# Pacing of the table gathers on the GpSimd queue in the edge passes b, c and d

A Trainium2 kernel in raw Bass, reviewed for correctness before it was run.

## The reference

~~~python
import numpy as np
import jax
import jax.numpy as jnp
def _softmax(x, axis=-1):
    return jax.nn.softmax(x, axis=axis)
def _gelu(x):
    return jax.nn.gelu(x, approximate=True)
def _silu(x):
    return jax.nn.silu(x)
def _sigmoid(x):
    return jax.nn.sigmoid(x)
def _layernorm(x, axis=-1, eps=1e-05):
    m = jnp.mean(x, axis=axis, keepdims=True)
    v = jnp.var(x, axis=axis, keepdims=True)
    return (x - m) / jnp.sqrt(v + eps)
def _scatter_add(tgt, idx, src, axis=0):
    return tgt.at[idx].add(src)
def _segment_sum(src, seg, n):
    return jax.ops.segment_sum(src, seg, n)
kernel_name = 'mk_gnn_resnorm_d4_gnn_r8_adf535'
def setup_inputs(seed: int=0):
    np.random.seed(seed)
    _w = jnp.asarray
    def _rec_inputs():
        import jax
        import jax.numpy as jnp
        _gk = jax.random.key(seed)
        x = -0.000202 + 1 * jax.random.normal(jax.random.fold_in(_gk, 1), (12500, 64), jnp.float32)
        src = jax.random.randint(jax.random.fold_in(_gk, 2), (400000,), 0, 12500, jnp.int32)
        dst = jnp.minimum((12500 * jax.random.uniform(jax.random.fold_in(_gk, 3), (400000,)) ** 2.0).astype(jnp.int32), 99999)
        _o = jnp.argsort(dst, stable=True)
        src = src[_o]
        dst = dst[_o]
        edge_attr_64 = 0.000189758 + 1.00013 * jax.random.normal(jax.random.fold_in(_gk, 13), (400000, 64), jnp.float32)
        edge_type_8 = jax.random.randint(jax.random.fold_in(_gk, 15), (400000,), 0, 8, jnp.int32)
        node_type_4 = jax.random.randint(jax.random.fold_in(_gk, 16), (12500,), 0, 4, jnp.int32)
        return (x, src, dst, edge_attr_64, edge_type_8, node_type_4)
    x, src, dst, edge_attr_64, edge_type_8, node_type_4 = _rec_inputs()
    def _L0_gnn_setup():
        import jax, jax.numpy as jnp
        import numpy as np
        N_NODES = 12500
        N_EDGES = 200000
        IN_CH = 64
        OUT_CH = 64
        key = jax.random.key(seed)
        ks = jax.random.split(key, 6)
        x = jax.random.normal(ks[0], (N_NODES, IN_CH), dtype=jnp.float32)
        edge_index = jax.random.randint(ks[1], (2, N_EDGES), 0, N_NODES, dtype=jnp.int64)
        W1 = jax.random.normal(ks[2], (2 * IN_CH, OUT_CH), dtype=jnp.float32) * (1.0 / np.sqrt(2 * IN_CH))
        b1 = jnp.zeros((OUT_CH,), dtype=jnp.float32)
        W2 = jax.random.normal(ks[3], (OUT_CH, OUT_CH), dtype=jnp.float32) * (1.0 / np.sqrt(OUT_CH))
        b2 = jnp.zeros((OUT_CH,), dtype=jnp.float32)
        return {'x': x, 'edge_index': edge_index, 'W1': W1, 'b1': b1, 'W2': W2, 'b2': b2}
    _L0_gnn_all = _L0_gnn_setup()
    _L0_gnn_in = {k: v for k, v in _L0_gnn_all.items() if k in ('W1', 'b1', 'W2', 'b2')}
    del _L0_gnn_all
    def _L1_gnn_setup():
        import jax, jax.numpy as jnp
        import numpy as np
        N_NODES = 6250
        N_EDGES = 100000
        N_GRAPHS = 128
        D = 64
        key = jax.random.key(seed)
        ks = jax.random.split(key, 8)
        x = jax.random.normal(ks[0], (N_NODES, D), dtype=jnp.float32)
        edge_index = jax.random.randint(ks[1], (2, N_EDGES), 0, N_NODES, dtype=jnp.int64)
        edge_attr = jax.random.normal(ks[2], (N_EDGES, D), dtype=jnp.float32)
        u = jax.random.normal(ks[3], (N_GRAPHS, D), dtype=jnp.float32)
        batch = jnp.sort(jax.random.randint(ks[4], (N_NODES,), 0, N_GRAPHS, dtype=jnp.int64))
        W1 = jax.random.normal(ks[5], (3 * D, D), dtype=jnp.float32) * (1.0 / np.sqrt(3 * D))
        b1 = jnp.zeros((D,), dtype=jnp.float32)
        W2 = jax.random.normal(ks[6], (D, D), dtype=jnp.float32) * (1.0 / np.sqrt(D))
        b2 = jnp.zeros((D,), dtype=jnp.float32)
        return {'x': x, 'edge_index': edge_index, 'edge_attr': edge_attr, 'u': u, 'batch': batch, 'W1': W1, 'b1': b1, 'W2': W2, 'b2': b2}
    _L1_gnn_all = _L1_gnn_setup()
    _L1_gnn_in = {k: v for k, v in _L1_gnn_all.items() if k in ('u', 'W1', 'b1', 'W2', 'b2')}
    del _L1_gnn_all
    def _L2_gnn_setup():
        import jax, jax.numpy as jnp
        import numpy as np
        N_NODES = 12500
        N_EDGES = 125000
        D_IN = 64
        D_OUT = 64
        GROUPS = 3
        key = jax.random.key(seed)
        ks = jax.random.split(key, 7)
        feature = jax.random.normal(ks[0], (N_NODES, D_IN), dtype=jnp.float32)
        src = jax.random.randint(ks[1], (N_EDGES,), 0, N_NODES)
        dst = jax.random.randint(ks[2], (N_EDGES,), 0, N_NODES)
        W_gc = jax.random.normal(ks[3], (D_IN, GROUPS), dtype=jnp.float32)
        b_gc = jax.random.normal(ks[4], (1, GROUPS), dtype=jnp.float32)
        W_lin = jax.random.normal(ks[5], (D_OUT, D_IN), dtype=jnp.float32) * (1.0 / np.sqrt(D_IN))
        b_lin = jax.random.normal(ks[6], (D_OUT,), dtype=jnp.float32) * 0.01
        return {'feature': feature, 'src': src, 'dst': dst, 'W_gc': W_gc, 'b_gc': b_gc, 'W_lin': W_lin, 'b_lin': b_lin}
    _L2_gnn_all = _L2_gnn_setup()
    _L2_gnn_in = {k: v for k, v in _L2_gnn_all.items() if k in ('W_gc', 'b_gc', 'W_lin', 'b_lin')}
    del _L2_gnn_all
    def _L3_gnn_setup():
        import jax, jax.numpy as jnp
        import numpy as np
        N, E = (5000, 80000)
        IN, H, HS = (64, 4, 16)
        NT, ET = (4, 8)
        def typed_linear(x, W, types):
            out = jnp.zeros((x.shape[0], W.shape[-1]), x.dtype)
            for t in range(W.shape[0]):
                out = out + jnp.where((types == t)[:, None], x @ W[t], 0.0)
            return out
        def typed_head_linear(z, W, types):
            out = jnp.zeros_like(z)
            for t in range(W.shape[1]):
                out = out + jnp.where((types == t)[:, None, None], jnp.einsum('ehd,hdo->eho', z, W[:, t]), 0.0)
            return out
        key = jax.random.key(seed)
        ks = jax.random.split(key, 12)
        x = jax.random.normal(ks[0], (N, IN), jnp.float32)
        ntype = jax.random.randint(ks[1], (N,), 0, NT)
        etype = jax.random.randint(ks[2], (E,), 0, ET)
        src = jax.random.randint(ks[3], (E,), 0, N)
        dst = jax.random.randint(ks[4], (E,), 0, N)
        s_in = 1.0 / np.sqrt(IN).astype(np.float32)
        s_hs = 1.0 / np.sqrt(HS).astype(np.float32)
        s_m = 1.0 / np.sqrt(H * HS).astype(np.float32)
        Wk = jax.random.normal(ks[5], (NT, IN, H * HS), jnp.float32) * s_in
        Wq = jax.random.normal(ks[6], (NT, IN, H * HS), jnp.float32) * s_in
        Wv = jax.random.normal(ks[7], (NT, IN, H * HS), jnp.float32) * s_in
        Wa = jax.random.normal(ks[8], (NT, H * HS, H * HS), jnp.float32) * s_m
        rel_att = jax.random.normal(ks[9], (H, ET, HS, HS), jnp.float32) * s_hs
        rel_msg = jax.random.normal(ks[10], (H, ET, HS, HS), jnp.float32) * s_hs
        rel_pri = jnp.ones((H, ET), jnp.float32)
        return {'x': x, 'ntype': ntype, 'etype': etype, 'src': src, 'dst': dst, 'Wk': Wk, 'Wq': Wq, 'Wv': Wv, 'Wa': Wa, 'rel_att': rel_att, 'rel_msg': rel_msg, 'rel_pri': rel_pri}
    _L3_gnn_all = _L3_gnn_setup()
    _L3_gnn_in = {k: v for k, v in _L3_gnn_all.items() if k in ('Wk', 'Wq', 'Wv', 'Wa', 'rel_att', 'rel_msg', 'rel_pri')}
    del _L3_gnn_all
    return {'x': x, 'src': src, 'dst': dst, 'edge_attr_64': edge_attr_64, 'edge_type_8': edge_type_8, 'node_type_4': node_type_4, 'L0_gnn_W1': _L0_gnn_in['W1'], 'L0_gnn_b1': _L0_gnn_in['b1'], 'L0_gnn_W2': _L0_gnn_in['W2'], 'L0_gnn_b2': _L0_gnn_in['b2'], 'L1_gnn_u': _L1_gnn_in['u'], 'L1_gnn_W1': _L1_gnn_in['W1'], 'L1_gnn_b1': _L1_gnn_in['b1'], 'L1_gnn_W2': _L1_gnn_in['W2'], 'L1_gnn_b2': _L1_gnn_in['b2'], 'L2_gnn_W_gc': _L2_gnn_in['W_gc'], 'L2_gnn_b_gc': _L2_gnn_in['b_gc'], 'L2_gnn_W_lin': _L2_gnn_in['W_lin'], 'L2_gnn_b_lin': _L2_gnn_in['b_lin'], 'L3_gnn_Wk': _L3_gnn_in['Wk'], 'L3_gnn_Wq': _L3_gnn_in['Wq'], 'L3_gnn_Wv': _L3_gnn_in['Wv'], 'L3_gnn_Wa': _L3_gnn_in['Wa'], 'L3_gnn_rel_att': _L3_gnn_in['rel_att'], 'L3_gnn_rel_msg': _L3_gnn_in['rel_msg'], 'L3_gnn_rel_pri': _L3_gnn_in['rel_pri']}
def reference(x, src, dst, edge_attr_64, edge_type_8, node_type_4, L0_gnn_W1, L0_gnn_b1, L0_gnn_W2, L0_gnn_b2, L1_gnn_u, L1_gnn_W1, L1_gnn_b1, L1_gnn_W2, L1_gnn_b2, L2_gnn_W_gc, L2_gnn_b_gc, L2_gnn_W_lin, L2_gnn_b_lin, L3_gnn_Wk, L3_gnn_Wq, L3_gnn_Wv, L3_gnn_Wa, L3_gnn_rel_att, L3_gnn_rel_msg, L3_gnn_rel_pri):
    import jax
    import jax.numpy as jnp
    def _L0_gnn_ref(x, edge_index, W1, b1, W2, b2):
        import jax, jax.numpy as jnp
        import numpy as np
        N_NODES = 12500
        N_EDGES = 200000
        IN_CH = 64
        OUT_CH = 64
        src = edge_index[0]
        dst = edge_index[1]
        x_i = x[dst]
        x_j = x[src]
        edge_features = jnp.concatenate([x_i, x_j - x_i], axis=-1)
        h = jax.nn.relu(edge_features @ W1 + b1)
        edge_messages = h @ W2 + b2
        out = jax.ops.segment_max(edge_messages, dst, num_segments=x.shape[0])
        return jnp.where(jnp.isfinite(out), out, jnp.zeros_like(out))
    def _L1_gnn_ref(x, edge_index, edge_attr, u, batch, W1, b1, W2, b2):
        import jax, jax.numpy as jnp
        import numpy as np
        N_NODES = 6250
        N_EDGES = 100000
        N_GRAPHS = 128
        D = 64
        n_nodes = x.shape[0]
        src = edge_index[0]
        sums = jax.ops.segment_sum(edge_attr, src, num_segments=n_nodes)
        cnt = jax.ops.segment_sum(jnp.ones((edge_attr.shape[0],), edge_attr.dtype), src, num_segments=n_nodes)
        v_e = sums / jnp.maximum(cnt, 1.0)[:, None]
        comb = jnp.concatenate([x, v_e, u[batch]], axis=1)
        h = jax.nn.relu(comb @ W1 + b1)
        out = jax.nn.relu(h @ W2 + b2)
        return out
    def _L2_gnn_ref(feature, src, dst, W_gc, b_gc, W_lin, b_lin):
        import jax, jax.numpy as jnp
        import numpy as np
        N_NODES = 12500
        N_EDGES = 125000
        D_IN = 64
        D_OUT = 64
        GROUPS = 3
        N = feature.shape[0]
        msg_sum = jax.ops.segment_sum(feature[src], dst, num_segments=N)
        deg = jax.ops.segment_sum(jnp.ones_like(src, dtype=feature.dtype), dst, num_segments=N)
        h = jnp.where(deg[:, None] > 0, msg_sum / jnp.maximum(deg, 1.0)[:, None], 0.0)
        ge = jax.nn.relu(h @ W_gc + b_gc)
        top = jnp.max(ge, axis=-1, keepdims=True)
        mask = (ge == top).astype(h.dtype)
        h = h * jnp.sum(mask, axis=-1, keepdims=True)
        return h @ W_lin.T + b_lin
    def _L3_gnn_ref(x, ntype, etype, src, dst, Wk, Wq, Wv, Wa, rel_att, rel_msg, rel_pri):
        import jax, jax.numpy as jnp
        import numpy as np
        N, E = (5000, 80000)
        IN, H, HS = (64, 4, 16)
        NT, ET = (4, 8)
        def typed_linear(x, W, types):
            out = jnp.zeros((x.shape[0], W.shape[-1]), x.dtype)
            for t in range(W.shape[0]):
                out = out + jnp.where((types == t)[:, None], x @ W[t], 0.0)
            return out
        def typed_head_linear(z, W, types):
            out = jnp.zeros_like(z)
            for t in range(W.shape[1]):
                out = out + jnp.where((types == t)[:, None, None], jnp.einsum('ehd,hdo->eho', z, W[:, t]), 0.0)
            return out
        n = x.shape[0]
        h_heads, hs = (rel_att.shape[0], rel_att.shape[-1])
        sqrt_d = jnp.asarray(np.sqrt(hs), x.dtype)
        k = typed_linear(x, Wk, ntype).reshape(n, h_heads, hs)
        q = typed_linear(x, Wq, ntype).reshape(n, h_heads, hs)
        v = typed_linear(x, Wv, ntype).reshape(n, h_heads, hs)
        ke, qe, ve = (k[src], q[dst], v[src])
        kw = typed_head_linear(ke, rel_att, etype)
        qw = typed_head_linear(qe, rel_att, etype)
        a = (kw * qw).sum(-1) * rel_pri[:, etype].T / sqrt_d
        m = typed_head_linear(ve, rel_msg, etype)
        amax = jax.ops.segment_max(a, dst, num_segments=n)
        ex = jnp.exp(a - amax[dst])
        denom = jax.ops.segment_sum(ex, dst, num_segments=n)
        alpha = ex / denom[dst]
        h = jax.ops.segment_sum(m * alpha[:, :, None], dst, num_segments=n)
        h = h.reshape(n, h_heads * hs)
        return typed_linear(h, Wa, ntype)
    edge_index = jnp.stack([src, dst])
    batch0 = jnp.zeros((12500,), jnp.int32)
    x = _layernorm(x + _L0_gnn_ref(x, edge_index, L0_gnn_W1, L0_gnn_b1, L0_gnn_W2, L0_gnn_b2), axis=-1)
    x = _layernorm(x + _L1_gnn_ref(x, edge_index, edge_attr_64, L1_gnn_u, batch0, L1_gnn_W1, L1_gnn_b1, L1_gnn_W2, L1_gnn_b2), axis=-1)
    x = _layernorm(x + _L2_gnn_ref(x, src, dst, L2_gnn_W_gc, L2_gnn_b_gc, L2_gnn_W_lin, L2_gnn_b_lin), axis=-1)
    x = _layernorm(x + _L3_gnn_ref(x, node_type_4, edge_type_8, src, dst, L3_gnn_Wk, L3_gnn_Wq, L3_gnn_Wv, L3_gnn_Wa, L3_gnn_rel_att, L3_gnn_rel_msg, L3_gnn_rel_pri), axis=-1)
    return x
_drawn_inputs = setup_inputs
def setup_inputs(seed=0):
    import zlib
    import numpy as np
    out = dict(_drawn_inputs(seed))
    spreads = {'L0_gnn_b1': (0.0, 0.1),
     'L0_gnn_b2': (0.0, 0.1),
     'L1_gnn_b1': (0.0, 0.1),
     'L1_gnn_b2': (0.0, 0.1),
     'L3_gnn_rel_pri': (1.0, 0.2)}
    factors = {'L2_gnn_W_gc': 8.0, 'L2_gnn_b_lin': 4.533}
    for name, (base, spread) in spreads.items():
        noise = np.random.default_rng([zlib.crc32(name.encode()), seed]).standard_normal(out[name].shape)
        drawn = base * np.exp(spread * noise) if base else spread * noise
        out[name] = jnp.asarray(drawn.astype(out[name].dtype))
    for name, factor in factors.items():
        out[name] = (out[name] * factor).astype(out[name].dtype)
    return out
~~~

## The kernel before

This version passed the check below.

Parts that the change does not touch are left out, as marked.

~~~python
from contextlib import ExitStack
import concourse.bass as bass
from concourse import mybir
P = 128
SUB = 5
KS = 5
COLS = SUB * KS
F = 64
NB = 7
H, HD, ET, NTY = 4, 16, 8, 4
HR = HD + 1
ROW3 = H * (HR + 1)
AGW = F + 1
LN_EPS = 1e-5
FAR = 1.0e30
SKIP = 1.0e6
F32 = mybir.dt.float32
BF16 = mybir.dt.bfloat16
I32 = mybir.dt.int32
U8 = mybir.dt.uint8
ALU = mybir.AluOpType
ACT = mybir.ActivationFunctionType
AX = mybir.AxisListType.X
# ... lines 24 to 36 left out
def gnn_program(nc, x, src, dst, attr, etype, ntype, w, out):
    N, E = x.shape[0], src.shape[0]
    J = E // P
    CL = J // SUB
    T = J // COLS
    NG = T * KS
    NC = P * SUB
    NT = -(-N // P)
    NP = NT * P
    NBAT = NT // NB
    LAST = N - (NT - 1) * P
    assert E == P * SUB * CL and T * KS == CL and T % 2 == 1 and NT % NB == 0 and NBAT % 2 == 0 and NBAT >= 4
    AGR = NP + P
    def scratch(name, shape, dt=F32):
        return nc.dram_tensor(name, shape, dt, kind="Internal").ap()
# ... lines 52 to 68 left out
    with ExitStack() as ctx, ExitStack() as ctx_a, ExitStack() as ctx_e, ExitStack() as ctx_l:
        def sb(name, shape, dt=F32, stack=ctx):
            return stack.enter_context(nc.sbuf_tensor(name, shape, dt))
        def sem(name):
            return ctx.enter_context(nc.semaphore(name))
        pair = [ctx.enter_context(nc.psum_tensor(f"pair{i}", [P, 1024], F32)) for i in range(2)]
        bank = [ctx.enter_context(nc.psum_tensor(f"bank{i}", [P, 512], F32)) for i in range(4)]
# ... lines 76 to 125 left out
        A = ctx_a
# ... lines 127 to 140 left out
        L = ctx_l
# ... lines 142 to 175 left out
        EDG = ctx_e
# ... lines 177 to 218 left out
        d_t1, d_q, d_pr, d_ar, d_mp, d_m, d_dm, d_ex, d_wm, d_ta, d_acc, d_st = [
            sem("d_" + n) for n in ("keep", "side", "prod", "score", "open", "max", "diff", "exp", "wmsg",
                                    "decay", "acc", "staged")]
        g_in = {c: [sem(f"{c}_gat{i}") for i in range(KS)] for c in "bcd"}
        e_in = {c: [sem(f"{c}_side_in{i}") for i in range(2)] for c in "bd"}
        r_out = {c: [sem(f"{c}_run_out{i}") for i in range(2)] for c in "bcd"}
# ... lines 225 to 240 left out
        ZR = 9
        AFL = AGR // P * AGW
        AGG_Z = 16 * SUB * -(-AFL // (COLS * F))
# ... lines 244 to 270 left out
            hs = slice(h * HD, (h + 1) * HD)
            loads.append((rat[hs, :, hs], w["L3_rel_att_T"][h]))
            loads.append((w_rel[F + h * HD:F + (h + 1) * HD, :, F + h * HD:F + (h + 1) * HD],
                          w["L3_gnn_rel_msg"][h].rearrange("e d o -> d e o")))
        loads.append((pri[:], w["L3_gnn_rel_pri"].rearrange("(a h) e -> a h e", a=1).partition_broadcast(F)
                      .rearrange("p a h e -> p (a h) e")))
        W_IN = 16 * len(loads)
        block = ctx.enter_context(nc.Block())
        @block.sync
        def _(sp):
            ids = lambda v: v.rearrange("(p s i) -> p s i", p=P, s=SUB)
            sp.dma_start(dst_i[:], ids(dst)).then_inc(ids_in, 16)
            sp.wait_ge(zeroed, ZR)
            sp.dma_start(src_i[:, :, 0:CL], ids(src)).then_inc(ids_in, 16)
            sp.dma_start(t_idx[:, :, 0:CL], ids(etype)).then_inc(ids_in, 16)
            sp.dma_start(x_sb[:, 0:NT - 1, :], node_tiles(x[0:N - LAST, :])).then_inc(x_in, 16)
            sp.dma_start(x_sb[0:LAST, NT - 1, :], x[N - LAST:N, :]).then_inc(x_in, 16)
            with nc.allow_non_contiguous_dma("small index rows"):
                sp.dma_start(nt_i[:, 0:NT - 1], ntype[0:N - LAST].rearrange("(t p) -> p t", p=P)).then_inc(x_in, 16)
                sp.dma_start(nt_i[0:LAST, NT - 1:NT], ntype[N - LAST:N].rearrange("(p a) -> p a", a=1)).then_inc(x_in, 16)
                dv = dst.rearrange("(q i) -> q i", i=CL)
                sp.dma_start(joins_i[0:1, 0, :], dv[:, 0:1].rearrange("q a -> a q")).then_inc(oob_in, 16)
                sp.dma_start(joins_i[0:1, 1, :], dv[:, CL - 1:CL].rearrange("q a -> a q")).then_inc(oob_in, 16)
            with nc.allow_non_contiguous_dma("weights"):
                for d, s in loads:
                    sp.dma_start(d, s).then_inc(w_in, 16)
            for r in range(SUB):
                flat = agg_d[r].rearrange("(p a) f -> p (a f)", p=P)
                for o in range(0, flat.shape[1], COLS * F):
                    n = min(COLS * F, flat.shape[1] - o)
                    sp.dma_start(flat[:, o:o + n], zeros[:, 0:n]).then_inc(agg_z, 16)
            with loop(sp, 0, NBAT - 1, 2) as b:
                for i in range(2):
                    sp.wait_ge(l_b, b + (i + 1))
                    sp.dma_start(node_tiles(tab_b)[:, bass.ds((b + i) * NB, NB), :], bst[i][:]).then_inc(l_out[i], 16)
            sp.wait_ge(l_a, NBAT + 1)
            sp.dma_start(node_tiles(tab_a), side[:]).then_inc(l_ao, 16)
            def load_attr(t, tp, first):
                if not first:
                    sp.wait_ge(a_red, t * KS - KS + 1)
                sp.dma_start(at[tp][:].rearrange("p s k f -> p s (k f)"),
                             chains(attr)[:, :, bass.ds(t * (KS * F), KS * F)]).then_inc(a_ld[tp], 16)
            each_iteration(sp, load_attr)
            def first_out(n):
                sp.wait_ge(fr, 16 * SUB * (n + 1))
                sp.dma_start(chains(starts_d)[:, :, 0:F], first_rows[:]).then_inc(fr_w, 16)
                sp.wait_ge(fr_w, 16 * (n + 1))
            sp.wait_ge(scat, 16 * NT)
            first_out(0)
            def edge_io(c, side_done, run_done, run_d, width, with_side):
                def load(t, tp):
                    sp.dma_start(edge0[tp][:].rearrange("p s k f -> p s (k f)"),
                                 chains(starts_d)[:, :, bass.ds(t * (KS * F), KS * F)]).then_inc(e_in[c][tp], 16)
                def store(t, tp):
                    sp.dma_start(chains(run_d)[:, :, bass.ds(t * (KS * width), KS * width)],
                                 run_view(tp, width).rearrange("p s k f -> p s (k f)")).then_inc(r_out[c][tp], 16)
                def body(t, tp):
                    if with_side:
                        sp.wait_ge(side_done, t * KS)
                        load(t + 1, 1 - tp)
                    sp.wait_ge(run_done, t * KS)
                    store(t - 1, 1 - tp)
                if with_side:
                    load(0, 0)
                    load(1, 1)
                with loop(sp, 1, T - 3, 2) as t:
                    body(t, 1)
                    body(t + 1, 0)
                body(T - 2, 1)
                sp.wait_ge(run_done, (T - 1) * KS)
                store(T - 2, 1)
                sp.wait_ge(run_done, T * KS)
                store(T - 1, 0)
                for tp in range(2):
                    sp.wait_ge(r_out[c][tp], 16 + 16 * ((T + 1 - tp) // 2))
            def carry_out(n, car, width):
                sp.wait_ge(k_row, n + 1)
                sp.dma_start(car[0:NC, :].rearrange("(c p) f -> p c f", p=P), full[:, :, 0:width]).then_inc(k_out, 16)
                sp.dma_start(car[NC:NC + 1, :], neutral[0:1, 0:width]).then_inc(k_out, 16)
            edge_io("b", b_a, b_s, run0, F, True)
            carry_out(0, car0, F)
            def agg_in(b, bp):
                for r in range(SUB):
                    sp.dma_start(ac[bp][:, r, :, :], node_tiles(agg_d[r][0:NP, :])[:, bass.ds(b * NB, NB), :]
                                 ).then_inc(n_ac[bp], 16)
            def table_out(c, b, table):
                sp.wait_ge(n_use[c], b + 1)
                sp.dma_start(node_tiles(table)[:, bass.ds(b * NB, NB), :], x_sb[:, bass.ds(b * NB, NB), :]
                             ).then_inc(n_out[c], 16)
            for r in range(SUB):
                sp.wait_ge(a_sc[r], 16 * NG)
            agg_in(0, 0)
            agg_in(1, 1)
            with loop(sp, 0, NBAT - 3, 2) as b:
                for i in range(2):
                    table_out("1", b + i, tab_x2)
                    agg_in(b + i + 2, i)
            for b in range(NBAT - 2, NBAT):
                table_out("1", b, tab_x2)
            edge_io("c", None, c_s, run2, F, False)
            carry_out(1, car2, F)
            t_rows = tab_t.rearrange("(t p e) f -> p t (e f)", p=P, e=ET)
            with loop(sp, 0, NT - 1, 2) as n:
                for i in range(2):
                    sp.wait_ge(ta3, n * 2 + (2 * i + 4))
                    sp.dma_start(t_rows[:, bass.ds(n + i, 1), :], trow[i][:].rearrange("p e f -> p (e f)").unsqueeze(1)
                                 ).then_inc(t_o[i], 16)
            sp.wait_ge(tq, NT)
            sp.dma_start(node_tiles(tab_q), side[:]).then_inc(n_out["2"], 16)
            sp.wait_ge(scat, 2 * 16 * NT)
            first_out(1)
            edge_io("d", d_q, d_acc, run3, ROW3, True)
            carry_out(2, car3, ROW3)
            sp.wait_ge(n_use["3"], NBAT)
            sp.dma_start(node_tiles(out[0:N - LAST, :]), x_sb[:, 0:NT - 1, :]).then_inc(o_out, 16)
            sp.dma_start(out[N - LAST:N, :], x_sb[0:LAST, NT - 1, :]).then_inc(o_out, 16)
            sp.wait_ge(o_out, 32)
        @block.gpsimd
        def _(pool):
            pool.memset(ident[:], 0.0).then_inc(cst_p, 1)
            pool.memset(upper[:], 1.0).then_inc(cst_p, 1)
            pool.iota(iota_i[:], [[1, P]], base=0, channel_multiplier=0).then_inc(cst_p, 1)
            pool.iota(spare_i[:], [[0, 1]], base=NP, channel_multiplier=1).then_inc(cst_p, 1)
            pool.wait_ge(cst_p, 4)
            pool.affine_select(out=ident[:], in_=ident[:], compare_op=ALU.not_equal, fill=1.0, base=0,
                               pattern=[[-1, P]], channel_multiplier=1).then_inc(cst_p, 1)
            pool.affine_select(out=upper[:], in_=upper[:], compare_op=ALU.is_ge, fill=0.0, base=-1,
                               pattern=[[1, P]], channel_multiplier=-1).then_inc(cst_p, 1)
            pool.wait_ge(agg_z, AGG_Z)
            def scatter_add(t, tp, first):
                for k in range(KS):
                    n = t * KS + k
                    pool.wait_ge(a_row, n + 1)
                    pool.nop(nofuse=True)
                    pool.wait_ge(a_idx, n + 1)
                    pool.nop(nofuse=True)
                    for r in range(SUB):
                        if not (first and k == 0):
                            pool.wait_ge(a_sc[r], n * 16)
                            pool.nop(nofuse=True)
                        pool.indirect_dma_start(
                            agg_d[r], rows(agg_d[r], ag_idx[:, k, r:r + 1]), sums[:, k, r, :], None,
                            bounds_check=AGR - 1, oob_is_err=True, compute_op=ALU.add).then_inc(a_sc[r], 16)
            each_iteration(pool, scatter_add)
            def to_starts(n, table, table_ready, ready):
                pool.wait_ge(table_ready, ready)
                pool.wait_ge(a_done, 1)
                pool.wait_ge(e0_z, 16 * T)
                if n:
                    pool.wait_ge(fr_w, 16)
                    for tp in range(2):
                        pool.wait_ge(e_in["b"][tp], 16 * ((T + 1 - tp) // 2))
                for i in range(SUB):
                    pool.indirect_dma_start(first_rows[:, i, :], None, table, rows(table, first_i[:, i:i + 1])
                                            ).then_inc(fr, 16)
                for t in range(NT):
                    pool.indirect_dma_start(starts_d, rows(starts_d, start_x[:, t:t + 1]), side[:, t, :], None,
                                            bounds_check=E - 1, oob_is_err=False).then_inc(scat, 16)
            to_starts(0, tab_a, l_ao, 16)
            for i in range(2):
                pool.wait_ge(l_out[i], 16 + 8 * NBAT)
            def gathers(c, table, width, staged, per, used):
                def body(t, tp, first):
                    pool.wait_ge(staged, (t + 1) * per)
                    pool.nop(nofuse=True)
                    for k in range(KS):
                        if not first:
                            pool.wait_ge(used, t * KS + (k - KS + 1))
                            pool.nop(nofuse=True)
                        for s in range(SUB):
                            pool.indirect_dma_start(gat[:, k, s, 0:width], None, table,
                                                    rows(table, gi[tp][:, s, k:k + 1])).then_inc(g_in[c][k], 16)
                each_iteration(pool, body)
            def node_rows(c, run_d, car, width, n):
                def batch(b, bp):
                    pool.wait_ge(n_st[c], b * 2 + 2)
                    pool.nop(nofuse=True)
                    for i in range(NB):
                        pool.indirect_dma_start(r1[bp][:, i, 0:width], None, run_d,
                                                rows(run_d, est[bp][:, i:i + 1])).then_inc(n_r[c][bp], 16)
                        pool.indirect_dma_start(r2[bp][:, i, 0:width], None, car,
                                                rows(car, cst[bp][:, i:i + 1])).then_inc(n_r[c][bp], 16)
                tag = {"1": "b", "2": "c", "3": "d"}[c]
                for tp in range(2):
                    pool.wait_ge(r_out[tag][tp], 16 + 16 * ((T + 1 - tp) // 2))
                pool.wait_ge(k_out, 32 * (n + 1))
                batch(0, 0)
                batch(1, 1)
                with loop(pool, 2, NBAT - 1, 2) as b:
                    for i in range(2):
                        pool.wait_ge(n_use[c], b + (i - 1))
                        pool.nop(nofuse=True)
                        batch(b + i, i)
            gathers("b", tab_b, F, b_st, 3, b_u)
            node_rows("1", run0, car0, F, 0)
            pool.wait_ge(n_out["1"], 16 * NBAT)
            gathers("c", tab_x2, F, c_st, 2, c_s)
            node_rows("2", run2, car2, F, 1)
            to_starts(1, tab_q, n_out["2"], 16)
            for i in range(2):
                pool.wait_ge(t_o[i], 16 + 8 * NT)
            gathers("d", tab_t, 2 * F, d_st, 3, d_wm)
            node_rows("3", run3, car3, ROW3, 2)
        @block.scalar
        def _(act):
            act.wait_ge(zeroed, ZR)
            act.wait_ge(x_in, 64)
            def stage_x(b):
                act.activation(xst[:], x_sb[:, bass.ds(b * NB, NB), :], ACT.Copy).then_inc(l_st, 1)
            stage_x(0)
            with loop(act, 0, NBAT - 1, 2) as b0:
                for i in range(2):
                    b = b0 + i
                    act.wait_ge(l_tr, b + 1)
                    stage_x(b + 1)
                    act.activation(xTs[i][:, 0:4, :], pair[0][0:F, 0:512].rearrange("p (c n) -> p c n", c=4),
                                   ACT.Copy).then_inc(l_ev, 1)
                    act.activation(xTs[i][:, 4:NB, :], pair[0][0:F, 512:512 + (NB - 4) * P]
                                   .rearrange("p (c n) -> p c n", n=P), ACT.Copy).then_inc(l_ev, 1)
                    act.wait_ge(l_mm, b + 1)
                    act.wait_ge(l_out[i], b * 8 + (16 if i == 0 else 8))
                    act.activation(bst[i][:], pair[1][:, 0:NB * P].rearrange("p (c n) -> p c n", n=P)[:, :, F:2 * F],
                                   ACT.Copy).then_inc(l_b, 1)
            def stage_a(t, tp):
                cs = bass.ds(t * KS, KS)
                act.activation(st_hi[tp][:], s_hi[:, :, cs], ACT.Copy, scale=float(P)).then_inc(a_st, 1)
                act.activation(st_lo[tp][:], s_lo[:, :, cs], ACT.Copy).then_inc(a_st, 1)
                act.activation(st_dh[tp][:], d_hi[:, :, cs], ACT.Copy).then_inc(a_st, 1)
                act.activation(st_dl[tp][:], d_lo[:, :, cs], ACT.Copy).then_inc(a_st, 1)
                act.activation(st_s[tp][:], src_i[:, :, cs], ACT.Copy).then_inc(a_st, 1)
                act.activation(st_d[tp][:], src_i[:, :, cs], ACT.Identity, bias=spare[:, 0:1], scale=-1.0
                               ).then_inc(a_st, 1)
            act.wait_ge(prep, 1)
            stage_a(0, 0)
            def phase_a(t, tp, first):
                act.dma_start(starts_d.rearrange("(p j) f -> p (j f)", p=P)[:, bass.ds(t * (COLS * F), COLS * F)],
                              zeros[:]).then_inc(e0_z, 16)
                for k in range(KS):
                    n = t * KS + k
                    act.wait_ge(a_eq, n + 1)
                    if not (first and k < 2):
                        act.wait_ge(a_red, n - 1)
                    act.activation(same_bf[(tp + k) % 2][:], same[(tp + k) % 2][:], ACT.Copy).then_inc(a_sb, 1)
                    act.wait_ge(a_red, n + 1)
                    if not first:
                        for r in range(SUB):
                            act.wait_ge(a_sc[r], n * 16 - 16 * (KS - 1))
                    act.activation(sums[:, k, :, :],
                                   bank[(tp + k) % 2][:, 0:SUB * AGW].rearrange("p (c f) -> p c f", c=SUB),
                                   ACT.Copy).then_inc(a_row, 1)
                    if k == 2:
                        if not first:
                            act.wait_ge(a_idx, t * KS)
                        stage_a(t + 1, 1 - tp)
            each_iteration(act, phase_a)
            def stage(c, st, index, t, tp, with_pen):
                cs = bass.ds(t * KS, KS)
                act.activation(gi[tp][:], index[:, :, cs], ACT.Copy).then_inc(st, 1)
                act.activation(ct[tp][:], cont[:, :, cs], ACT.Copy).then_inc(st, 1)
                if with_pen:
                    act.activation(pn[tp][:], cont[:, :, cs], ACT.Copy, bias=-FAR, scale=FAR).then_inc(st, 1)
            act.wait_ge(a_done, 1)
            stage("b", b_st, src_i, 0, 0, True)
            def phase_b(t, tp, first):
                for k in range(KS):
                    n = t * KS + k
                    act.wait_ge(b_tr, n + 1)
                    if not (first and k < 2):
                        act.wait_ge(b_msg, n - 1)
                    q = (tp + k) % 2
                    act.activation(hT[q][:, 0:2, :], bank[q][:, 0:256].rearrange("p (c n) -> p c n", c=2),
                                   ACT.Relu).then_inc(b_h, 1)
                    act.activation(hT[q][0:F, 2, :], bank[q][0:F, 256:384], ACT.Relu).then_inc(b_h, 1)
                    if k == 2:
                        if not first:
                            act.wait_ge(b_s, t * KS)
                        stage("b", b_st, src_i, t + 1, 1 - tp, True)
            each_iteration(act, phase_b)
            def stage_nodes(c, b, bp):
                act.activation(est[bp][:], end_x[:, bass.ds(b * NB, NB)], ACT.Copy).then_inc(n_st[c], 1)
                act.activation(cst[bp][:], car_x[:, bass.ds(b * NB, NB)], ACT.Copy).then_inc(n_st[c], 1)
            def root(c, b, i):
                act.wait_ge(n_s[c], b)
                act.activation(sm[:, 2, :], sm[:, 1, :], ACT.Sqrt, bias=eps_c[:, 0:1], scale=1.0 / F
                               ).then_inc(n_a2[c], 1)
            def node_loop(c, body):
                stage_nodes(c, 0, 0)
                stage_nodes(c, 1, 1)
                with loop(act, 0, NBAT - 1, 2) as b:
                    for i in range(2):
                        body(b + i)
                        act.wait_ge(n_r[c][i], b * (16 * NB) + 32 * NB)
                        stage_nodes(c, b + (i + 2), i)
            def stage1(b):
                root("1", b * 2 + 1, 0)
                act.wait_ge(n_m["1"], b * 3 + 1)
                act.activation(cT[:, 0:4, :], pair[0][:, 0:512].rearrange("p (c n) -> p c n", c=4),
                               ACT.Copy).then_inc(n_a2["1"], 1)
                act.activation(cT[:, 4:NB, :], pair[0][:, 512:NB * P].rearrange("p (c n) -> p c n", n=P),
                               ACT.Copy).then_inc(n_a2["1"], 1)
                act.wait_ge(n_m["1"], b * 3 + 2)
                act.activation(hTn[:, 0:4, :], pair[1][0:F, 0:512].rearrange("p (c n) -> p c n", c=4),
                               ACT.Relu, bias=c_1[:, 0:1]).then_inc(n_a2["1"], 1)
                act.activation(hTn[:, 4:NB, :], pair[1][0:F, 512:NB * P].rearrange("p (c n) -> p c n", n=P),
                               ACT.Relu, bias=c_1[:, 0:1]).then_inc(n_a2["1"], 1)
                root("1", b * 2 + 2, 1)
            node_loop("1", stage1)
            act.wait_ge(n_use["1"], NBAT)
            stage("c", c_st, src_i, 0, 0, False)
            def phase_c(t, tp, first):
                if not first:
                    act.wait_ge(c_s, t * KS)
                stage("c", c_st, src_i, t + 1, 1 - tp, False)
            each_iteration(act, phase_c)
            def stage2(b):
                act.wait_ge(n_m["2"], b * 2 + 1)
                act.activation(cT[0:F, 0:4, :], pair[0][0:F, 0:512].rearrange("p (c n) -> p c n", c=4),
                               ACT.Copy).then_inc(n_a2["2"], 1)
                act.activation(cT[0:F, 4:NB, :], pair[0][0:F, 512:NB * P].rearrange("p (c n) -> p c n", n=P),
                               ACT.Copy).then_inc(n_a2["2"], 1)
                root("2", b + 1, 0)
            node_loop("2", stage2)
            def evac_xm(n, i):
                act.wait_ge(tp1, n + 1)
                act.activation(xmT[i][:], bank[i][:, 0:2 * P].rearrange("p (a n) -> p a n", a=2), ACT.Copy
                               ).then_inc(ta1, 1)
            def evac_kv(n, i):
                act.wait_ge(tp2, n + 1)
                act.activation(kvT[i][:], pair[0][:, 0:P], ACT.Copy).then_inc(ta2, 1)
            evac_xm(0, 0)
            evac_kv(0, 0)
            with loop(act, 0, NT - 1, 2) as n:
                for i in range(2):
                    evac_xm(n + (i + 1), 1 - i)
                    evac_kv(n + (i + 1), 1 - i)
                    act.wait_ge(tp4, n + (i + 1))
                    act.wait_ge(t_o[i], n * 8 + 16)
                    for hb in range(2):
                        act.activation(trow[i][:, 4 * hb:4 * hb + 4, :],
                                       pair[1][:, 512 * hb:512 * hb + 512].rearrange("p (e f) -> p e f", e=4),
                                       ACT.Copy).then_inc(ta3, 1)
            stage("d", d_st, t_idx, 0, 0, True)
            def phase_d(t, tp, first):
                for k in range(KS):
                    n = t * KS + k
                    q = (tp + k) % 2
                    act.wait_ge(d_dm, n * 2 + 2)
                    if not (first and k < 2):
                        act.wait_ge(d_acc, n - 1)
                    act.activation(al[q][:], dm[q][:, 0, :, :], ACT.Exp).then_inc(d_ex, 1)
                    act.activation(wm[q][:, :, :, HD], dm[q][:, 1, :, :], ACT.Exp).then_inc(d_ex, 1)
                    if k == 2:
                        if not first:
                            act.wait_ge(d_acc, t * KS)
                        stage("d", d_st, t_idx, t + 1, 1 - tp, True)
# ... lines 626 to 639 left out
        def _(pe):
            def transposes(dst_pair, source, m):
                pe.nop(nofuse=True)
                for i in range(NB):
                    last = pe.transpose(dst_pair[0:m, i * P:(i + 1) * P], source[:, i, 0:m], ident[:])
# ... lines 645 to 673 left out
            def rank_rows(t, tp, k, first):
                q = (tp + k) % 2
                n = t * KS + k
                if not (first and k < 2):
                    pe.wait_ge(a_eq, n - 1)
                for s in range(SUB):
# ... lines 680 to 685 left out
            def reduce_cols(t, tp, k, early, first_ever):
# ... lines 687 to 692 left out
                pe.wait_ge(a_sb, n + 1)
                if not early:
                    pe.wait_ge(a_row, n - 1)
                if not first_ever:
                    pe.wait_ge(a_tt, n)
                for s in range(SUB):
# ... lines 699 to 706 left out
            def phase_a(t, tp, first):
                pe.wait_ge(a_st, t * 6 + 6)
                for k in range(KS):
                    rank_rows(t, tp, k, first)
                    if k:
                        reduce_cols(t, tp, k - 1, first and k - 1 < 2, first and k == 1)
                reduce_cols(t, tp, KS - 1, False, False)
            each_iteration(pe, phase_a)
# ... lines 715 to 721 left out
            def rows_T(t, tp, k, early):
                q = (tp + k) % 2
                n = t * KS + k
                pe.wait_ge(b_u, n + 1)
                if not early:
                    pe.wait_ge(b_h, n * 2 - 2)
                pe.nop(nofuse=True)
                for i in range(2):
                    pe.transpose(bank[q][:, i * P:(i + 1) * P],
                                 ub[q][:, 2 * i:2 * i + 2, :].rearrange("p s f -> p (s f)"), ident[:])
                pe.transpose(bank[q][0:F, 2 * P:3 * P], ub[q][:, 4, :], ident[:]).then_inc(b_tr, 1)
            def messages(t, tp, k, early):
                q = (tp + k) % 2
                n = t * KS + k
                pe.wait_ge(b_h, n * 2 + 2)
                if not early:
                    pe.wait_ge(b_s, n - 1)
                o = bank[2 + q]
# ... lines 740 to 744 left out
            def phase_b(t, tp, first):
                for k in range(KS):
                    rows_T(t, tp, k, first and k < 2)
                    if k:
                        messages(t, tp, k - 1, first and k - 1 < 2)
                    elif not first:
                        messages(t - 1, 1 - tp, KS - 1, False)
            each_iteration(pe, phase_b)
# ... lines 753 to 787 left out
            def xm_T(n, i):
                pe.wait_ge(tv, n + 1)
                pe.nop(nofuse=True)
                for a in range(2):
                    last = pe.transpose(bank[i][:, a * P:(a + 1) * P],
# ... lines 793 to 827 left out
        def _(v):
            TT = v.tensor_tensor
            TS = v.tensor_scalar
# ... lines 831 to 901 left out
            def compare(t, tp, k, first):
                q = (tp + k) % 2
                n = t * KS + k
                early = first and k < 2
                v.wait_ge(a_bc, n + 1)
                if not early:
                    v.wait_ge(a_red, n - 1)
                TT(same[q][:], pair[q][:, 0:SUB * P].rearrange("p (s n) -> p s n", s=SUB),
# ... lines 910 to 916 left out
            def table_rows(t, tp, k, first):
                n = t * KS + k
                q = (tp + k) % 2
                v.wait_ge(a_red, n + 1)
                if not (first and k == 0):
                    v.wait_ge(a_idx, n)
                v.scalar_tensor_tensor(ag_t[:], bank[3][:, 0:SUB], 1.0, st_d[tp][:, :, k], ALU.min,
                                       ALU.mult).then_inc(a_tt, 1)
                if not first:
                    for r in range(SUB):
                        v.wait_ge(a_sc[r], n * 16 - 16 * (KS - 1))
# ... lines 928 to 940 left out
            W = lambda i: nwork[:, i, :]
# ... lines 942 to 984 left out
            def phase_b(t, tp, first):
                v.wait_ge(b_st, t * 3 + 3)
                v.wait_ge(e_in["b"][tp], sides(t, tp))
                for k in range(KS):
                    n = t * KS + k
                    back = (t, tp, k - 2) if k >= 2 else None if first else (t - 1, 1 - tp, k + KS - 2)
                    was_first = first and k == 2
                    if not (first and k == 0):
                        v.wait_ge(b_a, n)
                    TT(t1[:], cur[:], spread(ct[tp][:, :, k], F), ALU.mult).then_inc(b_t1, 1)
                    if back:
                        if not was_first:
                            v.wait_ge(b_s, n - 2)
                        open_max(*back, was_first)
                    v.wait_ge(b_t1, n + 1)
                    if not (first and k == 0):
                        v.wait_ge(b_u, n)
                    TT(cur[:], t1[:], edge0[tp][:, :, k, :], ALU.add).then_inc(b_a, 1)
                    if back:
                        run_max(*back)
                    v.wait_ge(g_in["b"][k], t * (16 * SUB) + 16 * SUB)
                    v.wait_ge(b_a, n + 1)
                    if not (first and k < 2):
                        v.wait_ge(b_tr, n - 1)
                    TT(ub[(tp + k) % 2][:], cur[:], gat[:, k, :, 0:F], ALU.add).then_inc(b_u, 1)
# ... lines 1010 to 1015 left out
            def carry(n, width, parts, run_done):
# ... lines 1017 to 1031 left out
                if n == 0:
                    v.tensor_tensor_scan(fT(0), JP, tT(0), -FAR, ALU.add, ALU.max).then_inc(k_fu, 1)
                elif n == 1:
                    v.tensor_tensor_scan(fT(0), J0, tT(0), 0.0, ALU.mult, ALU.add).then_inc(k_fu, 1)
                else:
# ... lines 1037 to 1098 left out
            def phase_c(t, tp, first):
                v.wait_ge(c_st, t * 2 + 2)
                v.wait_ge(r_out["c"][tp], sides(t, tp))
                for k in range(KS):
                    n = t * KS + k
                    if not (first and k == 0):
                        v.wait_ge(c_s, n)
                    TT(p1[:], previous(tp, k, F, first), spread(ct[tp][:, :, k], F), ALU.mult).then_inc(c_t1, 1)
                    v.wait_ge(c_t1, n + 1)
                    v.wait_ge(g_in["c"][k], t * (16 * SUB) + 16 * SUB)
                    TT(run_view(tp, F)[:, :, k, :], p1[:], gat[:, k, :, 0:F], ALU.add).then_inc(c_s, 1)
            each_iteration(v, phase_c)
# ... lines 1111 to 1153 left out
            def decay(t, tp, k, first):
                n, q = t * KS + k, (tp + k) % 2
                if not (first and k == 0):
                    v.wait_ge(d_acc, n)
                TT(ta[:], before3(tp, k, first)[:, :, :, 0:HR], spread(al[q][:], HR), ALU.mult).then_inc(d_ta, 1)
# ... lines 1159 to 1163 left out
            def phase_d(t, tp, first):
# ... lines 1165 to 1167 left out
                for k in range(KS):
                    n, q = t * KS + k, (tp + k) % 2
                    back = (t, tp, k - 1) if k else None if first else (t - 1, 1 - tp, KS - 1)
                    if not (first and k == 0):
                        v.wait_ge(d_q, n)
                    TT(t1[:], cur[:], spread(ct[tp][:, :, k], F), ALU.mult).then_inc(d_t1, 1)
                    if back:
                        weigh(*back)
                    v.wait_ge(d_t1, n + 1)
                    if not (first and k == 0):
                        v.wait_ge(d_pr, n)
                        v.wait_ge(d_ar, n)
                    TT(cur[:], t1[:], edge0[tp][:, :, k, :], ALU.add).then_inc(d_q, 1)
                    if back:
                        decay(*back, first and k == 1)
                    v.wait_ge(d_q, n + 1)
                    v.wait_ge(g_in["d"][k], t * (16 * SUB) + 16 * SUB)
                    TT(pr[:], gat[:, k, :, 0:F], cur[:], ALU.mult).then_inc(d_pr, 1)
                    if back:
                        accumulate(*back)
                    v.wait_ge(d_pr, n + 1)
                    if not (first and k == 0):
                        v.wait_ge(d_dm, n * 2)
                    v.tensor_reduce(ar[:], pr[:].rearrange("p s (h d) -> p s h d", h=H), AX, ALU.add
# ... lines 1192 to 1198 left out
                    v.wait_ge(d_m, n + 1)
                    if not (first and k < 2):
                        v.wait_ge(d_ex, n * 2 - 2)
                    TT(dm[q][:, 0], mp[:], mx, ALU.subtract).then_inc(d_dm, 1)
# ... lines 1203 to 1238 left out
_INS = ["x", "src", "dst", "edge_attr_64", "edge_type_8", "node_type_4"]
_WEIGHTS = ["L0_gnn_W1", "L0_gnn_b1", "L0_gnn_W2", "L0_gnn_b2", "L1_gnn_u", "L1_gnn_W1", "L1_gnn_b1",
            "L1_gnn_W2", "L1_gnn_b2", "L2_gnn_W_gc", "L2_gnn_b_gc", "L2_gnn_b_lin", "L3_gnn_Wk", "L3_gnn_Wq",
            "L3_gnn_Wv", "L3_gnn_Wa", "L3_gnn_rel_msg", "L3_gnn_rel_pri"]
def kernel(**inputs):
# ... lines 1244 to 1252 left out
    for name, a in laid.items():
        arrays[f"in_{name}"] = a
        aps[name] = nc.dram_tensor(f"in_{name}", a.shape, _mybir.dt.from_np(a.dtype), kind="ExternalInput").ap()
    shape = laid["x"].shape
    out = nc.dram_tensor("out_0", shape, _mybir.dt.float32, kind="ExternalOutput").ap()
# ... lines 1258 to 1261 left out
~~~

## The change

The change limits how far the GpSimd queue runs ahead with indirect gathers in the three edge passes. After the third gather of a column is issued, the queue waits until the previous column's five gathers have landed, so about eight are outstanding at most. The first column of a trip waits on the last column of the trip before. The existing completion semaphores `g_in[c][k]` are reused, so no buffer or semaphore is added.

~~~diff
--- before.py
+++ after.py
@@ -437,8 +437,14 @@
                         if not first:
                             pool.wait_ge(used, t * KS + (k - KS + 1))
                             pool.nop(nofuse=True)
                         for s in range(SUB):
+                            if s == 3 and k:
+                                pool.wait_ge(g_in[c][k - 1], t * (16 * SUB) + 16 * SUB)
+                                pool.nop(nofuse=True)
+                            elif s == 3 and not first:
+                                pool.wait_ge(g_in[c][KS - 1], t * (16 * SUB))
+                                pool.nop(nofuse=True)
                             pool.indirect_dma_start(gat[:, k, s, 0:width], None, table,
                                                     rows(table, gi[tp][:, s, k:k + 1])).then_inc(g_in[c][k], 16)
                 each_iteration(pool, body)
             def node_rows(c, run_d, car, width, n):
~~~

## The check

The check is the build for the chip, then a run in the instruction-level simulator with its race detector on. The run must end, and the outputs must be finite and agree with the reference within bounds. The ways it can end:

A. it passes
B. a data race: two accesses to the same memory (SBUF, PSUM or DRAM) that nothing orders, a PSUM bank conflict among them
C. a semaphore race: a wait that different increments can meet, or an increment or clear that is not ordered with a wait and can change what the wait sees
D. deadlock or hang: instructions wait on each other for ever, whether the build finds the cycle, the simulator stops, or the run times out
E. NaN or inf turns up in an output or on the way
F. wrong values: finite, but they differ from the reference by more than the check allows
G. a read of memory that was never written or still holds another tile's data, or an access out of bounds
H. the build refuses the kernel: no space, an operand or instruction that the hardware rules do not allow, or a check of the builder such as low-precision accumulation
I. the chip stops the program with an error

## The review, before the run

**What changes.** Only `gathers` is touched, and only by waits on the issuing queue. No address, shape, dtype or operand changes, and no increment is added or removed. An added wait can break the run in three ways. Its value may never be reached, different increments may be able to meet it, or the builder may refuse it.

**Counts, k >= 1.** Each column of a trip issues `SUB` = 5 gathers, each with `.then_inc(g_in[c][k], 16)`, so a column's semaphore gains 80 per trip. At trip t the five gathers of column k-1 are already issued when the queue reaches s == 3 of column k. The semaphore can therefore reach exactly 80(t+1), and the wait asks for `t * (16 * SUB) + 16 * SUB`, the same number. At t = 0, k = 1 that is 80 of 80. At the last trip, t = 124 (J = 3125, CL = 625, T = 125), it is 10000 of 10000. The vector engine already waits for this value on these semaphores.

**Counts, k = 0.** For t >= 1 the wait is `g_in[c][KS - 1]` >= 80t. Column 4 has been issued in trips 0 to t-1, which gives exactly 80t. At t = 0 the `elif s == 3 and not first` branch is skipped. `first` marks trip 0 only: T is odd, trip 0 stands alone, and the remaining 124 trips pair up. Elsewhere the code uses `first` the same way to drop waits on earlier trips.

**Deadlock.** Every gather waited on comes earlier in the same queue's program order. Once issued, it needs no other engine to complete. The `staged` and `used` waits that gated it were passed before issue. The new wait therefore adds no edge from GpSimd to vector or scalar progress. The queue already waits on its own DMAs in `scatter_add` with `pool.wait_ge(a_sc[r], n * 16)`.

**Semaphore ambiguity.** Five DMAs share one semaphore, so an intermediate value would prove nothing. The Trainium skill's page "DMA: Bandwidth & Descriptors" warns that increments from several DMAs in flight can mix. Here each wait asks for the total of everything issued on that semaphore so far. The next increments to `g_in[c][k-1]` come from trip t+1, later in the same queue, so they cannot help meet it. The vector engine's wait keeps its guard: the next refill of column k waits for `used` >= tKS + k + 1.

**Buffers.** `gi[tp]` is still read only after `staged`, and after trip 0 of a pass `gat[:, k, s, 0:width]` is still rewritten only after `used`. The order of the gathers is unchanged, so no access loses its ordering. The last trip leaves column 4 without a new wait, but the vector engine waits for it and later phases chain from that, as before.

**In flight.** Just before the wait at s == 3 of column k, at most the five of column k-1 and three of column k are outstanding. That is eight, where previously the `used` gate alone allowed up to 25.

**Build.** `wait_ge` followed by `nop(nofuse=True)` is the idiom already used ahead of indirect DMAs. The values are a loop variable times a constant plus a constant. Per trip that is fewer distinct expressions than `scatter_add` uses on the same engine. `g_in` has keys b, c and d, which match the three calls.

**Values and time.** The data moved are identical. The waits add at most a DMA latency per column, over 625 columns in each of three passes, which is far from a stall.

**Least trusted place.** The k == 0 branch deserves the least trust, because it crosses a trip boundary and carries a different constant. A value of 80t + 80 there would hang, since column 4 of trip t is not yet issued; the code says 80t.

Chances: A 94%, B 0.5%, C 1.5%, D 2%, E 0.2%, F 0.5%, G 0.3%, H 0.8%, I 0.2%.

Forecast: A

## The result

The version passed the check. It also gave the right result on a Trainium2 chip.

## An earlier try

An earlier version of this change failed with a semaphore race:

~~~text
SemaphoreRace: Pool (I-1290) waits for semaphore $170 b_gat0 >= 16, which can be met by Pool (I-1276) (incremented it to 16) and also by Pool (I-1288) (incremented it to 80): on hardware the wait may pass after either.
~~~

From that version to this one:

~~~diff
--- before.py
+++ after.py
@@ -432,23 +432,23 @@
             def gathers(c, table, width, staged, per, used):
                 def body(t, tp, first):
                     pool.wait_ge(staged, (t + 1) * per)
                     pool.nop(nofuse=True)
                     for k in range(KS):
                         if not first:
                             pool.wait_ge(used, t * KS + (k - KS + 1))
                             pool.nop(nofuse=True)
                         for s in range(SUB):
-                            if k:
-                                pool.wait_ge(g_in[c][k - 1], t * (16 * SUB) + 16 * (s + 1))
+                            if s == 3 and k:
+                                pool.wait_ge(g_in[c][k - 1], t * (16 * SUB) + 16 * SUB)
                                 pool.nop(nofuse=True)
-                            elif not first:
-                                pool.wait_ge(g_in[c][KS - 1], t * (16 * SUB) - 16 * (SUB - 1 - s))
+                            elif s == 3 and not first:
+                                pool.wait_ge(g_in[c][KS - 1], t * (16 * SUB))
                                 pool.nop(nofuse=True)
                             pool.indirect_dma_start(gat[:, k, s, 0:width], None, table,
                                                     rows(table, gi[tp][:, s, k:k + 1])).then_inc(g_in[c][k], 16)
                 each_iteration(pool, body)
             def node_rows(c, run_d, car, width, n):
                 def batch(b, bp):
                     pool.wait_ge(n_st[c], b * 2 + 2)
                     pool.nop(nofuse=True)
                     for i in range(NB):
~~~

## Why

The change adds two waits to the GpSimd queue and alters nothing else. They must be met by one state of the semaphore only, be reachable, and leave every older ordering in place. The riskiest place is the value waited for, and the earlier try shows how it can go wrong.

**The value.** A column's five gathers all carry `.then_inc(g_in[c][k], 16)`. They may be in flight together and may finish in any order. The earlier try waited, before gather s of column k, for `t * (16 * SUB) + 16 * (s + 1)` on the previous column's semaphore. At t = 0, k = 1, s = 0 that is `b_gat0 >= 16`, with all five gathers of column 0 already issued. The tool refused it: the wait "can be met by Pool (I-1276) (incremented it to 16) and also by Pool (I-1288) (incremented it to 80)". The author of such a wait wants "the first gather has landed", but 16 can come from any of them.

The present lines ask for `t * (16 * SUB) + 16 * SUB` when k >= 1 and `t * (16 * SUB)` when k = 0. Each is the sum of everything issued on that semaphore up to that point. It is met only when the last outstanding increment arrives, whichever gather that is, so order no longer matters. From the earlier try to this one the waits at s = 0, 1, 2 and 4 went, and the value at s = 3 rose from 64 to 80 above the trip's base when k >= 1, and from 80t - 16 to 80t when k = 0. Moving the wait to s = 3 but keeping `16 * (s + 1)` would have left a partial count of 64 of 80, with the same ambiguity (not run).

**No later increment can help.** For k >= 1 the next gather on `g_in[c][k - 1]` belongs to trip t + 1 and stands later in the same queue, behind this wait. For k = 0 the next gather on `g_in[c][KS - 1]` is in column 4 of trip t, also behind the wait. The total cannot be passed by an early refill.

**Reachability.** For k >= 1, the five gathers of column k - 1 stand before the wait in code order. At k = 0 the queue has issued column 4 in trips 0 to t - 1, which is 80t. Column 4 of trip t stands after the wait. Had the k = 0 branch asked for 80t + 80, the waiter would come first and the gathers that could satisfy it would come later on the same queue, so it would never pass (not run). In trip 0 the branch is skipped by `not first`; no gather of column 4 has been issued yet.

**No new cycle.** An issued gather needs no step from the vector or scalar engine to finish. Its own conditions, the `staged` and `used` waits, were passed before issue. So the new waits tie GpSimd only to its own earlier DMAs.

**Buffers.** After trip 0 of a pass, a slot of `gat` is rewritten only after `pool.wait_ge(used, t * KS + (k - KS + 1))`, and the vector engine reads it only after its own wait for the full 80(t + 1). Both lines are unchanged, and the version before passed with them.

**What is not settled.** No run shown measures time, so whether the pacing helps is open. That at most eight gathers are outstanding follows from counting lines and was not observed. The helper `each_iteration` is among the lines left out, so the meaning of `first` rests on how the shown code uses it.

## On a chip

A simulator pass leaves open how the gathers really overlap and in what order their increments land; the full-total waits do not depend on that order. This rests on the Trainium skill's page "DMA: Bandwidth & Descriptors", by which only the full count means that all data has landed, and on the run on a Trainium2 chip, which gave the right result. Speed on the chip is shown by nothing here.

## The review in hindsight

The forecast was right. The deciding step was "Five DMAs share one semaphore, so an intermediate value would prove nothing", followed by the check that each wait "asks for the total of everything issued on that semaphore so far". That is exactly the line between this version and the earlier try, whose partial count of 16 was refused. The review also closed the other side by noting that the next increments come from trip t + 1, later in the same queue. That holds for k >= 1; for k = 0 they come from column 4 of trip t, which also stands behind the wait.

The count for the k = 0 branch, 80t against 80t + 80, was a reasonable place to distrust, though the wait refused in the earlier try was in the k >= 1 branch, and the review named the hang that the larger value would give.

One step is firmer than its support: "trip 0 stands alone, and the remaining 124 trips pair up" describes `each_iteration`, which is left out above. It is a fair inference from T being odd and from the other uses of `first`, and the passing run agrees with it.

## What to carry to other kernels

When several DMAs in flight increment one semaphore, wait for the sum of everything issued on it so far; a partial count that different DMAs can meet is a semaphore race. When pacing a queue on its own DMAs, count for every branch what that queue has issued before the wait in code order, above all where a loop wraps to the next trip. Then check that the next increment on that semaphore stands behind the wait.
